# A change to a kernel

A Trainium2 kernel in raw Bass. Each change is traced through the code before it is run; then its result is given, and at the end why.

## The inputs

The reference program's inputs, by name, type and shape:

~~~text
L0_attn_a_hidden_states: float32 [2, 512, 512]
L0_attn_a_q_codes: int32 [512, 4096]
L0_attn_a_q_scales: float32 [4, 4096]
L0_attn_a_k_codes: int32 [512, 1024]
L0_attn_a_k_scales: float32 [4, 1024]
L0_attn_a_v_codes: int32 [512, 1024]
L0_attn_a_v_scales: float32 [4, 1024]
L0_attn_a_o_codes: int32 [4096, 512]
L0_attn_a_o_scales: float32 [32, 512]
L0_attn_b_Wq: float32 [512, 512]
L0_attn_b_Wk: float32 [512, 128]
L0_attn_b_Wv: float32 [512, 128]
L0_attn_b_Wo: float32 [512, 512]
L0_ffn_gate_w: float32 [8, 512]
L0_ffn_lora_A: float32 [8, 64, 512]
L0_ffn_lora_B: float32 [8, 512, 64]
~~~

## The kernel

This version passes the check below. Parts that the changes do not touch are left out, as marked.

~~~python
from contextlib import ExitStack
import numpy as np
import concourse.bass as bass
from concourse import mybir
F32 = mybir.dt.float32
F16 = mybir.dt.float16
BF16 = mybir.dt.bfloat16
I32 = mybir.dt.int32
U32 = mybir.dt.uint32
ALU = mybir.AluOpType
ACT = mybir.ActivationFunctionType
AX = mybir.AxisListType.X
P = 128
B, S, D = 2, 512, 512
TOK = B * S
NT = TOK // P
ST = S // P
KT = D // P
EPS = 1e-5
A_HEADS, KV_HEADS, A_HD = 32, 8, 128
GROUP = A_HEADS // KV_HEADS
B_HEADS, B_HD = 32, 16
B_ST = 4 * B_HD
B_VD = B_HD + 1
# ... lines 25 to 54 left out
RING = [("q", 2), ("cc", 6), ("oo", 3),
# ... lines 56 to 63 left out
TAIL_BANK = {3: 6, 4: 5, 5: 1, 6: 6, 7: 4}
T_OFF = {0: 0, 1: S, 3: S + 3 * P, 2: 2 * S}
LN_BANK = {0: (0, 1, 0, 1, 6, 1, 6, 6), 2: (2, 3, 2, 3, 2, 3, 2, 3)}
XN_BANK = {1: (3, 2), 3: (4, 3)}
HALF = NT // 2
GATE_BANK = [(7, 4), (5, 7)]
MT_BANK = [2, 0]
PEAK_BANK = 5
CTX_BANK = 5
# ... lines 73 to 79 stand in the diff
EARLY = 5
B_MASK_W, B_MASK = 0, 2 * P
B_CONSTS = 3 * P
MAX_AT = 3 * B_HD
MAX_DN, MAX_W = 2.0 ** -15, -2.0 ** 15
LOADS = 10
LOTS = (("lora_a", "gate", "lora_b"), ("b_q", "b_kv", "b_o"))
WEIGHTS = LOTS[0] + LOTS[1]
W_COLS = {"lora_a": KT * EXPERTS * RANK, "lora_b": KT * D, "b_q": KT * D, "b_kv": KT * 2 * KV_HEADS * B_HD,
          "b_o": KT * D, "gate": KT * EXPERTS}
QUANT = ("q", "k", "v", "o")
QUANT_COLS = {"q": P, "k": P // 4, "v": P // 4, "o": P}
def set_place(q):
    return q % KV_HEADS, q // KV_HEADS
def step_bank(at):
    return 4 - 2 * (at % 2) if at < EARLY else 2 * (at % 2)
# ... lines 96 to 101 left out
def ring_holder(kind, k, place):
    i = ring_place(kind, k) - 4
    while i >= -28:
        held, back = RING[i % 28], i < 0
        before = held[0] in ("cc", "oo")
        if place == "start":
            there = not back and held[0] == "n"
        elif place == "first":
            there = held[0] == "n" if back else not before
        elif place == "last":
            there = back or held[0] != "n"
        elif place == "tail":
            there = held[0] != "n" if back else before
        else:
            there = True
        if there:
            return held[0], held[1], int(back)
        i -= 4
    return None
def build(nc, t_in, out):
    ctx = ExitStack()
    with ctx:
        def sb(name, shape, dt):
            return ctx.enter_context(nc.sbuf_tensor(name, shape, dt))
        def sem(name):
            return ctx.enter_context(nc.semaphore(name))
        banks = ctx.enter_context(nc.psum_tensor("bank", [P, 8, 512], F32))
        bank = [banks[:, i] for i in range(8)]
# ... lines 130 to 134 left out
        ident = sb("ident", [P, P], F32)
# ... lines 136 to 186 left out
        def sa(name, shape, dt):
            return a_ctx.enter_context(nc.sbuf_tensor(name, shape, dt))
# ... lines 189 to 200 left out
        wq_lo = sa("wq_lo", [P, KT, 512], F16)
        wkv_hi = sa("wkv_hi", [P, 2, KT, P], F16)
        wkv_lo = sa("wkv_lo", [P, 2, KT, P], F16)
        wo_hi = sa("wo_hi", [P, 2, GROUP, D], F16)
        wo_lo = sa("wo_lo", [P, 2, GROUP, D], F16)
# ... lines 206 to 209 left out
        q_hi = arena[:, 0:2048].bitcast(F16).rearrange("p (s n) -> p s n", s=8)
        q_lo = arena[:, 2048:4096].bitcast(F16).rearrange("p (s n) -> p s n", s=8)
        ctx_hi = arena[:, 4096:6144].bitcast(F16).rearrange("p (s n) -> p s n", s=8)
        ctx_lo = arena[:, 6144:8192].bitcast(F16).rearrange("p (s n) -> p s n", s=8)
        k_hi = arena[:, 8192:8704].bitcast(F16).rearrange("p (s n) -> p s n", s=B)
        k_lo = arena[:, 8704:9216].bitcast(F16).rearrange("p (s n) -> p s n", s=B)
        v_hi = arena[:, 9216:9728].bitcast(F16).rearrange("p (s n) -> p s n", s=B)
        v_lo = arena[:, 9728:10240].bitcast(F16).rearrange("p (s n) -> p s n", s=B)
        raw = {"lora_a": qcode_f.rearrange("p g n -> p (g n)"), "lora_b": qscale[:].rearrange("p g n -> p (g n)"),
               "gate": kvscale[:].rearrange("p i g n -> p (i g n)")[:, 0:W_COLS["gate"]],
               "b_kv": kvcode_f.rearrange("p i g n -> p (i g n)"), "b_q": ocode_f.rearrange("p g n -> p (g n)"),
               "b_o": oscale[:].rearrange("p g n -> p (g n)")}
# ... lines 222 to 224 left out
        qt_b = sb("qt_b", [P, B_HEADS // 2, TOK], F16)
        kt_b = sb("kt_b", [P, KV_HEADS, TOK], F16)
        bv = sb("bv", [P, NT, KV_HEADS * B_VD + P // GROUP - B_VD + 1], F32)
        ctx_b = sb("ctx_b", [P, NT, D], F32)
        hs = sb("hs", [P, 2, D], F32)
        mt_hi = sb("mt_hi", [P, 2, D], F16)
        mt_lo = sb("mt_lo", [P, 2, D], F16)
# ... lines 232 to 243 left out
        hidden = hidden_.enter_context(nc.sbuf_tensor("hidden", [P, NT, EXPERTS * RANK], F32))
        hidden_.close()
        stage = ExitStack()
        def staged(name, shape, dt):
            return stage.enter_context(nc.sbuf_tensor(name, shape, dt))
# ... lines 249 to 259 stand in the diff
        def key_bank(load):
            return bank[KEY_BANKS[load % 3]]
        def a_bank(i, s):
            return (s % 2, 0) if i == 3 else A_BANK[i]
        def a_rows(i, s):
# ... lines 265 to 274 left out
        w_scaled, whi_done, wlo_done = (sem(n) for n in ("w_scaled", "whi_done", "wlo_done"))
# ... lines 276 to 296 left out
        bq_ps, bkv_ps, bq_mul, bk_mul, bq_rot, bk_rot, bq_hi, bk_hi, bv_done, bq_lo, bk_lo = (
            sem(n) for n in ("bq_ps", "bkv_ps", "bq_mul", "bk_mul", "bq_rot", "bk_rot", "bq_hi", "bk_hi",
                             "bv_done", "bq_lo", "bk_lo"))
        bkept, zeros_done, stacks_set = (sem(n) for n in ("bkept", "zeros_done", "stacks_set"))
        d_mturn = [sem(f"d_mturn{c}") for c in range(2)]
        d_mrows = [[sem(f"d_mrows{c}{i}") for i in range(2)] for c in range(2)]
        d_q, d_k = ([sem(f"{n}{i}") for i in range(2)] for n in ("d_q", "d_k"))
        d_sel, bs_ps, bs_read, bsplit, bsplit_done, bk_ps, bexp, brden, bctxt_ps, bctxt, bctx_ps, bctx = (
            sem(n) for n in ("d_sel", "bs_ps", "bs_read", "bsplit", "bsplit_done", "bk_ps", "bexp", "brden", "bctxt_ps",
                             "bctxt", "bctx_ps", "bctx"))
# ... lines 307 to 323 left out
        def rows_landed(c, t):
            return 16 * (HALF * (c // 2) + t // 2 + 1)
        block = ctx.enter_context(nc.Block())
        N_CONST = 3
        @block.sync
        def _(sp):
            x_in = t_in["x"].rearrange("b s d -> (b s) d").rearrange("(t p) d -> p t d", p=P)
            sp.dma_start(scn, t_in["scales"]).then_inc(d_scale, 16)
            sp.dma_start(ident[:], t_in["ident"]).then_inc(d_ident, 16)
            for t in range(ST):
                sp.dma_start(x[:, t], x_in[:, t]).then_inc(d_x[t], 16)
            load_codes(sp, "q", 0)
            load_scales(sp, "q", 0)
            for dst, src in ((cos_a, "cos_a"), (sin_a, "sin_a"), (mask_f, "mask")):
                sp.dma_start(dst[:], t_in[src]).then_inc(d_const, 16)
            sp.dma_start(x[:, ST:NT, :], x_in[:, ST:NT, :]).then_inc(d_x[ST], 16)
            load_codes(sp, "o", 0)
            load_scales(sp, "o", 0)
            for dst, src in ((cos_b, "cos_b"), (sin_b, "sin_b")):
                sp.dma_start(dst[:], t_in[src]).then_inc(d_table, 16)
            sp.dma_start(sel_f[:], t_in["sel"]).then_inc(d_sel, 16)
            def turn_head(j, s, first):
                sp.wait_ge(plo_done, 32 * j + 4 * s + 4)
                if not (first and s < 2):
                    sp.wait_ge(ctx_ps, 8 * j + s - 1)
                sp.dma_start_transpose(p_turned[:, s % 2], p_row[:, s % 2].rearrange("p c n -> p (c n)")
# ... lines 350 to 352 left out
                    turn_head(j, s, j == 0)
            def turn_rows(c, t):
                sp.wait_ge(xt_done, NT * c + t + 1)
                sp.dma_start_transpose(xt[:, :, :, t * P:(t + 1) * P].rearrange("p i k n -> p (i k) n"),
# ... lines 357 to 389 stand in the diff
            for t in range(NT):
                sp.wait_ge(y_added, NT + B * ST + t + 1)
                sp.dma_start(o_out[:, t, :], x[:, t, :]).then_inc(d_out, 16)
            sp.wait_ge(d_out, 16 * NT)
        @block.gpsimd
        def _(pool):
# ... lines 396 to 402 left out
            def ln_rsqrt(c, t):
                pool.wait_ge(ln_stat, 3 * (NT * c + t) + 3)
                pool.tensor_tensor(rstd[:, t:t + 1], mv[:, t, 1:2], minus_half[:], ALU.pow).then_inc(ln_rstd, 1)
# ... lines 406 to 416 left out
            def deq_q(j, h, n):
                pool.wait_ge(q_code, j)
                pool.wait_ge(d_wscale["q"], 16 * j + 16)
                c = slice(h * P, (h + 1) * P)
# ... lines 421 to 502 left out
            ln_rsqrt(0, 0)
            ln_rsqrt(0, 1)
            first_product("k")
            ln_rsqrt(0, 2)
            ln_rsqrt(0, 3)
# ... lines 508 to 513 left out
            ln_rsqrt(0, ST)
            first_low("q2")
            rope_add(0, ("k", 0))
            ln_rsqrt(0, ST + 1)
# ... lines 518 to 520 left out
            ln_rsqrt(0, ST + 2)
# ... lines 522 to 524 left out
            ln_rsqrt(0, ST + 3)
# ... lines 526 to 534 left out
            def w_low(n, part, parts):
                pool.wait_ge(whi_done, WEIGHTS.index(n) + 1)
                w = W_COLS[n] // parts
                c = slice(part * w, (part + 1) * w)
                pool.tensor_tensor(w_lo[n][:, c], raw[n][:, c], w_hi[n][:, c], ALU.subtract).then_inc(wlo_done, 1)
            largest()
            ln_rsqrt(1, 0)
            ln_rsqrt(1, 1)
            w_low("lora_a", 0, 4)
            ln_rsqrt(1, 2)
            w_low("lora_a", 1, 4)
            w_low("lora_a", 2, 4)
            w_low("lora_a", 3, 4)
            w_low("gate", 0, 1)
            ln_rsqrt(1, ST - 1)
# ... lines 550 to 557 stand in the diff
                        pool.wait_ge(wfull_done, 2 * ph + t // HALF + 1)
                    pool.wait_ge(h_done, NT * ph + t + 1)
                    if t >= 2:
                        pool.wait_ge(mt_ps, 2 * NT * ph + t - 1)
                    pool.tensor_tensor(hs[:, t % 2].rearrange("p (e r) -> p e r", e=EXPERTS),
# ... lines 563 to 565 left out
                    if ph == 0 and t in between:
                        w_low(*between[t])
            pool.wait_ge(wlo_done, 9)
            pool.memset(m_stack[:].rearrange("p k c i n -> p (k c i n)").bitcast(F32), 0.0).then_inc(zeros_done, 1)
            pool.memset(max_dn[:], MAX_DN).then_inc(zeros_done, 1)
            pool.wait_ge(d_sel, 16)
            pool.tensor_tensor(sel[:], sel_f[:], one[:].broadcast_to([P, B_CONSTS]), ALU.mult).then_inc(zeros_done, 1)
            pool.memset(bv[:, :, 0:KV_HEADS * B_VD].rearrange("p t (h d) -> p t h d", d=B_VD)[:, :, :, B_HD:B_VD], 1.0
# ... lines 574 to 581 stand in the diff
            twice = float(np.full(2, MAX_W, np.float16).view(np.float32)[0])
            pool.memset(q_stack[:].rearrange("p i n -> p (i n)").bitcast(F32).rearrange(
                "p (g w) -> p g w", w=B_ST // 2)[:, :, MAX_AT // 2:], 0.0).then_inc(stacks_set, 1)
            pool.memset(k_stack[:].rearrange("p i n -> p (i n)").bitcast(F32).rearrange(
                "p (g w) -> p g w", w=B_ST // 2)[:, :, MAX_AT // 2:], twice).then_inc(stacks_set, 1)
            def keys_low(t):
                pool.wait_ge(bk_hi, t + 1)
                st = k_stack[:, t % 2].rearrange("p (h e a d) -> p h e a d", h=KV_HEADS, e=4, a=2)
# ... lines 590 to 596 left out
            def keys_rot(t):
                i2 = t % 2
                pool.wait_ge(bk_mul, t + 1)
                pool.tensor_tensor(rk1[:, i2], rk1[:, i2], rk2[:, i2], ALU.add).then_inc(bk_rot, 1)
            def queries_low(t):
                i2 = t % 2
                pool.wait_ge(bq_hi, t + 1)
                st = q_stack[:, i2].rearrange("p (h a e d) -> p h a e d", h=B_HEADS, a=2, e=2)
                pool.tensor_tensor(st[:, :, 1, 0], rq1[:, i2].rearrange("p (h d) -> p h d", d=B_HD), st[:, :, 0, 0],
                                   ALU.subtract).then_inc(bq_lo, 1)
            def b_split(q, c):
# ... lines 608 to 610 left out
                term = m_stack[:, q % 2, c].rearrange("p i (f n) -> p i f n", f=2)[:, :, :, MAX_AT:MAX_AT + 2]
                pool.wait_ge(bs_read, STEP_AT[(q,) + LAST_OF[c]] + 1)
                if q >= 2:
                    pool.wait_ge(d_mturn[c], 16 * (q - 1))
# ... lines 615 to 620 left out
            def b_keep(q, kt, loads):
                pool.wait_ge(bexp, LOADS * q + loads)
                home = GROUP * ((q + 1) % 2)
                block = pt[:, home:home + GROUP, T_OFF[kt]:T_OFF[kt] + P]
                pool.affine_select(block, block, [[0, GROUP], [1, P]], ALU.is_ge, 0.0, base=0, channel_multiplier=-1).then_inc(bkept, 1)
            for t in range(NT):
# ... lines 627 to 635 stand in the diff
                    b_split(0, 0)
            keys_low(NT - 1)
            b_split(1, 0)
            b_split(1, 1)
            for q in range(SETS):
                if q + 2 < SETS:
# ... lines 642 to 644 left out
                if q + 2 < SETS:
# ... lines 646 to 648 left out
            for t in range(NT):
                ln_rsqrt(3, t)
            weighted(1)
        @block.scalar
        def _(act):
            def ln_hi(c, t):
                act.wait_ge(xt_ps, NT * (c // 2) + t + 1)
                act.activation(xt_hi[:, :, t * P:(t + 1) * P],
                               bank[LN_BANK[c][t]][:].rearrange("p (k n) -> p k n", k=KT),
                               ACT.Copy, scale=X_UP).then_inc(xthi_done, 1)
            def row_hi(c, t):
# ... lines 660 to 662 left out
                act.activation(rows[:, t % 2, 0], bank[XN_BANK[c][t % 2]][:], ACT.Copy, scale=X_UP).then_inc(xthi_done, 1)
# ... lines 664 to 671 left out
            def first_codes(name):
# ... lines 673 to 677 left out
                else:
                    h = slice(int(name[1]) * P, (int(name[1]) + 1) * P)
# ... lines 680 to 683 left out
            def first_high(name):
# ... lines 685 to 691 left out
                else:
                    h = slice(int(name[1]) * P, (int(name[1]) + 1) * P)
                    hi, w = wq_hi[:, :, h], qcode_f[:, :, h]
                act.activation(hi, w, ACT.Copy).then_inc(first_hi, 1)
# ... lines 696 to 720 left out
            def rope_hi(j, name):
# ... lines 722 to 724 left out
                act.activation((k_hi if kind == "k" else q_hi)[:, i], rt1[:, u % 2], ACT.Copy).then_inc(rothi_done, 1)
            def v_high(j, b):
                act.wait_ge(proj_ps, 12 * j + V_AT[b] + 1)
                act.activation(v_hi[:, b], bank[ring_bank("v", b)][:], ACT.Copy, scale=PROJ_DN
                               ).then_inc(vhi_done, 1)
            def a_exps(j, s):
                n = 8 * j + s
                act.wait_ge(smax_done, 4 * n + 4)
                act.activation(shift[:, s % 2], smax[:, s % 2], ACT.Copy, scale=c_score[:, 1:2]
                               ).then_inc(shift_done, 1)
                act.wait_ge(shift_done, n + 1)
                for i in PROB_ORDER:
                    c = A_ORDER.index(i)
                    act.activation(a_rows(i, s), a_rows(i, s), ACT.Exp, bias=shift[:, s % 2, c:c + 1], scale=c_score[:, 0:1],
# ... lines 739 to 749 stand in the diff
                        f, part, c = i % 2, i // 2 % 2, i // 4
                        act.activation(pt[:, home + 2 * c + f, part * S:(part + 1) * S], ps, ACT.Exp,
                                       scale=c_score_b[:, 0:1]).then_inc(bexp, 1)
                    else:
                        f = i - 8
                        act.activation(pt[:, home + f:home + f + 3:2, 2 * S:TRI], ps.rearrange("p (c n) -> p c n", c=2),
# ... lines 756 to 762 stand in the diff
                    act.wait_ge(d_turned[s % 2], 64 * j + 16 * (s // 2))
                for i in PROB_ORDER:
                    c = A_ORDER.index(i)
                    act.activation(p_row[:, s % 2, HI_AT[i]:HI_AT[i] + P_STEP * i + 1:P_STEP], turned_back(i, s),
                                   ACT.Copy, scale=rden[:, s % 2, c:c + 1]).then_inc(phi_done, 1)
            def ctx_high(j, kind, s):
                act.wait_ge(ctx_ps, 8 * j + s + 1)
                act.activation(ctx_hi[:, s], bank[ring_bank(kind, s)][:], ACT.Copy, scale=1.0 / P_UP
# ... lines 771 to 861 left out
            def w_scale(n):
                i = WEIGHTS.index(n)
                act.wait_ge(invw_done[i // 3], 1)
                act.activation(raw[n], raw[n], ACT.Copy, scale=inv_w[:, i:i + 1]).then_inc(w_scaled, 1)
            def w_high(n):
                act.wait_ge(w_scaled, WEIGHTS.index(n) + 1)
                act.activation(w_hi[n][:], raw[n], ACT.Copy).then_inc(whi_done, 1)
# ... lines 869 to 881 left out
            beside = [(w, n) for n in LOTS[1] for w in (w_scale, w_high)]
            def m_high(m, src_scale):
                act.wait_ge(mt_ps, m + 1)
                act.activation(mt_hi[:, m % 2], bank[MT_BANK[m % 2]][:],
                               ACT.Copy, scale=src_scale).then_inc(mthi_done, 1)
            def gate_exp(ph, h):
                ts = slice(h * HALF, (h + 1) * HALF)
                act.wait_ge(dif_done, 2 * ph + h + 1)
                act.activation(ex[:, ts], dif[:, ts], ACT.Exp, scale=c_gate[:, 0:1]).then_inc(ex_done, 1)
            def h_out(ph, t):
                act.wait_ge(h_ps, NT * ph + t + 1)
                act.activation(hidden[:, t], bank[t % 2][:], ACT.Copy).then_inc(h_done, 1)
            def experts(ph):
                c = 1 + 2 * ph
                m0 = ph * 2 * NT
                for t in range(3):
                    h_out(ph, t)
                    row_hi(c, 5 + t)
                for t in range(3, NT - 1):
# ... lines 901 to 916 stand in the diff
                i2 = t % 2
                act.wait_ge(bk_mul, t + 1)
                act.activation(heads_v(bv, t), bank[6 + t % 2][:, P:2 * P].rearrange("p (h d) -> p h d", d=B_HD),
                               ACT.Copy, scale=PROJ_DN_B).then_inc(bv_done, 1)
                act.wait_ge(bq_rot, t + 1)
                if t >= 2:
                    act.wait_ge(d_q[t % 2], 16 * (t // 2))
                st = q_stack[:, i2].rearrange("p (h a e d) -> p h a e d", h=B_HEADS, a=2, e=2)
                rq = rq1[:, i2].rearrange("p (h d) -> p h d", d=B_HD).unsqueeze(2)
                act.activation(st[:, :, 0], rq.broadcast_to([P, B_HEADS, 2, B_HD]), ACT.Copy).then_inc(bq_hi, 1)
                act.wait_ge(bk_rot, t + 1)
                if t >= 2:
                    act.wait_ge(d_k[t % 2], 16 * (t // 2))
                st = k_stack[:, i2].rearrange("p (h e a d) -> p h e a d", h=KV_HEADS, e=4, a=2)
                rk = rk1[:, i2].rearrange("p (h d) -> p h d", d=B_HD).unsqueeze(2)
                act.activation(st[:, :, :, 0], rk.broadcast_to([P, KV_HEADS, 4, B_HD]), ACT.Copy).then_inc(bk_hi, 1)
# ... lines 933 to 938 left out
            for q in range(SETS + 2):
                if q < SETS:
                    b_exps(q, range(LOADS - 2))
                if 1 <= q <= SETS:
                    b_ctx_out(q - 1)
                if q < SETS:
# ... lines 945 to 956 left out
        def _(pe):
# ... lines 958 to 961 left out
            def ln_t(c, t):
# ... lines 963 to 965 left out
                for k in range(KT):
                    mm = pe.transpose(bank[LN_BANK[c][t]][:, k * P:(k + 1) * P],
                                      xn[:, t % 2, k * P:(k + 1) * P], ident[:])
                mm.then_inc(xt_ps, 1)
            def keep_busy(k, n):
                for _ in range(n):
                    pe.matmul(bank[k][:, 0:S - P], mask_w[:, 0:P], mask_w[:, 0:S - P], start=True, stop=True)
            pe.wait_ge(d_ident, 16)
            pe.wait_ge(amaxq_done, 4)
            pe.transpose(bank[2][0:4, 0:P], amax_q[:], ident[:]).then_inc(redq, 1)
# ... lines 976 to 984 left out
            def ring_wait(j, kind, k, place):
# ... lines 986 to 988 left out
                name, i, back = held
                if name in ("c", "cc"):
                    pe.wait_ge(ctx_done, 8 * (j - back - (name == "cc")) + i + 1)
                elif name in ("o", "oo"):
                    pe.wait_ge(o_added, NT * (j - back - (name == "oo")) + i + 1)
                elif name == "n":
                    pe.wait_ge(proj_read, 12 * (j - back + 1) + PROJ_AT[i] + 1)
                else:
                    pe.wait_ge(proj_read, 12 * (j - back) + PROJ_AT[name, i] + 1)
            def project(j, kind, s, place):
# ... lines 999 to 1012 left out
                if kind == "v":
                    for t in range(ST):
                        c0 = (b * ST + t) * P
                        for g in range(KT):
                            mm = three(o_ap[:, t * P:(t + 1) * P], xt_hi[:, g, c0:c0 + P], xt_lo[:, g, c0:c0 + P],
                                       wkv_hi[:, 1, g], wkv_lo[:, 1, g], g, KT)
                else:
                    for g in range(KT):
# ... lines 1021 to 1023 left out
                        mm = three(o_ap[:], a_hi, a_lo, xt_hi[:, g, cols], xt_lo[:, g, cols], g, KT)
                mm.then_inc(proj_ps, 1)
            def scores(j, s, first, zeros_to=None):
# ... lines 1027 to 1033 left out
                for i in A_ORDER:
# ... lines 1035 to 1048 left out
                    mm = pe.matmul(o_ap, q_lo[:, s, qs], k_hi[:, b, 0:w], start=False, stop=True)
                    if i != 0:
                        mm.then_inc(s_ps, 1)
            def a_pv(j, kind, s, ring_j, place):
# ... lines 1053 to 1058 left out
                for kt in range(ST):
# ... lines 1060 to 1067 left out
                    mm = pe.matmul(o_ap, v_lo[:, b, vs], hi, start=False, stop=(kt == ST - 1))
                mm.then_inc(ctx_ps, 1)
            def a_out(j, half, kind, t, ring_j, place):
# ... lines 1071 to 1074 left out
                pe.wait_ge(ctx_done, 8 * j + GROUP * (b + 1))
                ts = slice((t % ST) * P, (t % ST + 1) * P)
                for hh in range(GROUP):
                    mm = three(bank[ring_bank(kind, t)][:], ctx_hi[:, b * GROUP + hh, ts],
                               ctx_lo[:, b * GROUP + hh, ts], wo_hi[:, half, hh], wo_lo[:, half, hh], hh, GROUP)
                mm.then_inc(o_ps, 1)
            def tail_out(t, heads):
# ... lines 1082 to 1086 left out
                pe.wait_ge(ctx_done, 8 * j + GROUP * b + heads[-1] + 1)
                ts = slice((t % ST) * P, (t % ST + 1) * P)
                for hh in heads:
                    mm = three(bank[TAIL_BANK[t]][:], ctx_hi[:, b * GROUP + hh, ts], ctx_lo[:, b * GROUP + hh, ts],
                               wo_hi[:, 1, hh], wo_lo[:, 1, hh], hh, GROUP)
                if heads[-1] == GROUP - 1:
                    mm.then_inc(o_ps, 1)
# ... lines 1094 to 1203 left out
            def turn(m, src, ready, count):
                pe.wait_ge(ready, count)
                if m >= 2:
                    pe.wait_ge(mt_done, m - 1)
                bk = bank[MT_BANK[m % 2]]
                for k in range(KT):
                    mm = pe.transpose(bk[:, k * P:(k + 1) * P], src[:, k * P:(k + 1) * P], ident[:])
                mm.then_inc(mt_ps, 1)
            def second(m, name):
                wh = w_hi[name][:].rearrange("p (k n) -> p k n", k=KT)
                wl = w_lo[name][:].rearrange("p (k n) -> p k n", k=KT)
                pe.wait_ge(mt_done, m + 1)
                if m >= 2:
                    pe.wait_ge(y_added, m - 1)
                for k in range(KT):
                    ks = slice(k * P, (k + 1) * P)
                    mm = three(bank[y_bank(m)][:], mt_hi[:, m % 2, ks], mt_lo[:, m % 2, ks], wh[:, k], wl[:, k], k, KT)
                mm.then_inc(y_ps, 1)
            def wide(out_ap, t, name, n, ks=range(KT)):
                wh = w_hi[name][:].rearrange("p (k n) -> p k n", k=KT)
                wl = w_lo[name][:].rearrange("p (k n) -> p k n", k=KT)
                ts = slice(t * P, (t + 1) * P)
                for k in ks:
                    mm = three(out_ap, xt_hi[:, k, ts], xt_lo[:, k, ts], wh[:, k], wl[:, k], k, KT)
                return mm
            def experts(ph):
                c = 1 + 2 * ph
                m0, f0 = ph * 2 * NT, ph * NT
                if ph == 0:
                    pe.wait_ge(wlo_done, 5)
                    pe.wait_ge(o_added, NT * (KV_HEADS - 1) + 3)
                for t in range(NT):
                    if t == NT - 1 and ph == 0:
                        pe.wait_ge(redw[1], 3)
                        pe.transpose(bank[PEAK_BANK][:, P:P + 3], w_peaks[0:3], ident[0:3, 0:3]).then_inc(redw[1], 1)
# ... lines 1239 to 1241 left out
                    if t == NT - 3 and ph == 0:
                        pe.wait_ge(amaxw_done[1], 3)
                        pe.transpose(bank[PEAK_BANK][0:3, 0:P], amax_w[:, 3:6], ident[:]).then_inc(redw[1], 1)
# ... lines 1245 to 1250 left out
                    wide(bank[GATE_BANK[ph][t // HALF]][:, e0:e0 + EXPERTS], t, "gate", EXPERTS).then_inc(g_ps, 1)
# ... lines 1252 to 1257 left out
                if ph == 0:
                    pe.wait_ge(wlo_done, 9)
# ... lines 1260 to 1270 left out
            def b_mask(out_at):
                for n in range(2):
                    w = B_MASK_W + n * P
                    m = B_MASK + n * P // 2
                    for f in range(2):
                        rows = slice(f * P // 2, (f + 1) * P // 2)
                        mm = pe.matmul(out_at[f][:, n * P // 2:(n + 1) * P // 2], sel[rows, w:w + P],
                                       sel[rows, m:m + P // 2], start=False, stop=(n == 1))
                return mm
            def b_scores(q, c, i):
                j, b = set_place(q)
                at = STEP_AT[q, c, i]
                if j == 0 and i == 3 and c == 0:
                    for i2 in range(2):
                        pe.wait_ge(d_q[i2], 16 * ST // 2 * (b + 1))
                        pe.wait_ge(d_k[i2], 16 * ST // 2 * (b + 1))
                if at >= 2:
                    pe.wait_ge(bs_read, at - 1)
                pieces = {1: ((0, 1, 0), (1, 1, 2 * P)), 2: ((c, 2, P), (c, 0, 0)), 3: ((c, 3, 0),)}[i]
                for pair, ti, o in pieces:
                    for f in range(2):
                        rows = slice(f * P // 2, (f + 1) * P // 2)
                        pe.matmul(bank[step_bank(at) + f][:, o:o + (ti + 1) * P],
                                  qt_b[rows, 2 * j + pair, b * S + ti * P:b * S + (ti + 1) * P],
                                  kt_b[rows, j, b * S:b * S + (ti + 1) * P], start=True, stop=False)
                    mm = b_mask([bank[step_bank(at) + f][:, o + ti * P:o + (ti + 1) * P] for f in range(2)])
                mm.then_inc(bs_ps, 1)
            def b_keys(q, step):
                j, b = set_place(q)
                load = LOADS * q + 2 * step
                heads = range(2)
                out_at = [key_bank(load + f) for f in heads]
                if load >= 2:
                    pe.wait_ge(bexp, load - 1)
                if step in (0, 2):
                    pe.wait_ge(d_mrows[step // 2][q % 2], 32 * (q // 2 + 1))
                if load == 0:
                    pe.wait_ge(bs_read, EARLY)
                if step == 4:
                    pieces = ((0, 2, 0), (1, 2, 2 * P))
                else:
                    c = step // 2
                    pieces = ((c, 1, 0), (c, 3, 3 * P)) if step % 2 else ((c, 0, 0),)
                for c, kt, o in pieces:
                    for f in heads:
                        rows = slice(f * P // 2, (f + 1) * P // 2)
                        mm = pe.matmul(out_at[f][:, o:o + S - kt * P], kt_b[rows, j, b * S + kt * P:b * S + (kt + 1) * P],
                                       qt_b[rows, 2 * j + c, b * S + kt * P:(b + 1) * S], start=True, stop=True)
                mm.then_inc(bk_ps, 2)
            pe.wait_ge(wlo_done, 9 + 4 + 2)
            def project_q(t, first=True, last=True):
# ... lines 1322 to 1325 left out
                mm = wide(bank[t % 2][:], t, "b_q", D, range(0 if first else KT // 2, KT if last else KT // 2))
                if last:
                    mm.then_inc(bq_ps, 1)
            def project_kv(t):
# ... lines 1330 to 1333 left out
                wide(bank[6 + t % 2][:, 0:2 * P], t, "b_kv", 2 * P).then_inc(bkv_ps, 1)
# ... lines 1335 to 1342 left out
            b_scores(0, 0, 3)
            project_q(NT - 1, last=False)
            b_scores(0, 0, 2)
            b_scores(0, BOTH, 1)
            project_q(NT - 1, first=False)
            b_scores(0, 1, 3)
            b_scores(0, 1, 2)
            project_kv(NT - 1)
            b_scores(1, 0, 3)
            pe.wait_ge(bq_mul, NT)
            b_scores(1, 0, 2)
            pe.wait_ge(bs_read, EARLY)
            keep_busy(CTX_BANK, 4)
            b_scores(1, BOTH, 1)
            keep_busy(CTX_BANK, 6)
            b_scores(1, 1, 3)
            pe.wait_ge(bv_done, NT)
            b_keys(0, 0)
            b_scores(1, 1, 2)
            keep_busy(CTX_BANK, 3)
            b_keys(0, 1)
# ... lines 1364 to 1371 stand in the diff
                    rows = slice(hh * P // GROUP, (hh + 1) * P // GROUP)
                    mm = pe.matmul(bank[CTX_BANK][rows, kt * P:S], bv[:, b * ST + kt, j * B_VD:j * B_VD + P // GROUP],
                                   pt[:, GROUP * ((quad + 1) % 2) + hh, T_OFF[kt]:T_OFF[kt] + w], start=(kt == 0),
                                   stop=(kt == ST - 1))
                if kt == ST - 1:
# ... lines 1377 to 1442 stand in the diff
        def _(dve):
            def power_of_two(value, inv, c, red, done, largest, steps):
                dve.wait_ge(red, steps)
                dve.tensor_scalar(value[:, c], largest, 1e-30, None, ALU.max).then_inc(red, 1)
# ... lines 1447 to 1461 left out
            def ln_norm(c, t):
# ... lines 1463 to 1465 left out
                elif t >= 2:
                    dve.wait_ge(xt_ps, NT * (c // 2) + t - 1)
                dve.wait_ge(ln_rstd, i + 1)
                to = bank[XN_BANK[c][t % 2]][:] if c % 2 else xn[:, t % 2]
                dve.tensor_scalar(to, x[:, t], mv[:, t, 0:1], rstd[:, t:t + 1], ALU.subtract,
# ... lines 1471 to 1500 left out
            dve.tensor_scalar(diag_q[:], ident[0:4, 0:4], top_q[:, 0:1], None, ALU.mult).then_inc(top_done, 1)
# ... lines 1502 to 1537 left out
            def rope(j, name):
# ... lines 1539 to 1544 left out
                ps = bank[ring_bank(*name, isinstance(j, int) and j == 0)]
                dve.tensor_tensor(rt2[0:h, u % 2], ps[h:P], sin_a[h:P], ALU.mult)
                dve.tensor_tensor(rt2[h:P, u % 2], ps[0:h], sin_a[0:h], ALU.mult)
                dve.tensor_tensor(rt1[:, u % 2], ps[:], cos_a[:], ALU.mult).then_inc(proj_read, 1)
# ... lines 1549 to 1595 left out
            def w_factors(lot):
# ... lines 1597 to 1607 left out
                dve.tensor_tensor(c_score_b[:, 0:1], p["b_q"], p["b_kv"], ALU.mult).then_inc(chain, 1)
                dve.tensor_tensor(c_out_b[:], p["b_kv"], p["b_o"], ALU.mult).then_inc(chain, 1)
# ... lines 1610 to 1743 left out
            def step(ins):
# ... lines 1745 to 1749 left out
            def gate_choice(ph, h):
                ts = slice(h * HALF, (h + 1) * HALF)
                tiles = range(h * HALF, (h + 1) * HALF)
                dve.wait_ge(g_ps, NT * ph + (h + 1) * HALF)
# ... lines 1754 to 1766 left out
            def gate_weights(ph, h):
                ts = slice(h * HALF, (h + 1) * HALF)
# ... lines 1769 to 1774 left out
                dve.tensor_tensor(wfull[:, ts], chosen[:, ts, 0], chosen[:, ts, 1], ALU.add).then_inc(wfull_done, 1)
# ... lines 1776 to 1814 left out
            def rope_products(src, o1, o2, t):
# ... lines 1816 to 1819 left out
                for a in range(2):
                    sn = sin_b[:, t % ST, a].unsqueeze(1)
                    dve.tensor_tensor(v2[:, :, a], s4[:, :, 1 - a], sn.broadcast_to([P, heads, H2]), ALU.mult)
                return dve.tensor_tensor(o1.rearrange("p (h d) -> p h d", d=H2),
                                         src.rearrange("p (h d) -> p h d", d=H2),
# ... lines 1825 to 1838 stand in the diff
                dve.wait_ge(bs_ps, at + 1)
                if q >= 2 and (c, i) in ((0, 3), (1, 3)):
                    dve.wait_ge(bsplit_done, 2 * (q - 2) + 2)
                if i == 2:
                    dve.tensor_reduce(smax_b[:, q % 2, c, :, 2], two[:, :, P:4 * P], AX, ALU.max)
                    last = dve.tensor_reduce(smax_b[:, q % 2, c, :, 0], two[:, :, 0:P], AX, ALU.max)
                elif i == 1:
                    last = dve.tensor_reduce(smax_b[:, q % 2, :, :, 1].rearrange("p c f -> p f c"),
                                             two.rearrange("p f (c n) -> p f c n", c=2), AX, ALU.max)
                else:
                    last = dve.tensor_reduce(smax_b[:, q % 2, c, :, i], two, AX, ALU.max)
                last.then_inc(bs_read, 1)
            def rope_q(t):
                dve.wait_ge(bq_ps, t + 1)
                if t >= 2:
                    dve.wait_ge(bq_lo, t - 1)
# ... lines 1855 to 1869 left out
            b_max(0, 0, 3)
            b_max(0, 0, 2)
            b_max(0, BOTH, 1)
            rope_q(NT - 1)
            b_max(0, 1, 3)
            b_max(0, 1, 2)
            rope_k(NT - 1)
            for c, i in SET_STEPS:
                b_max(1, c, i)
# ... lines 1879 to 1882 left out
            def out_add(t):
                y_add(NT + t, t, c_out_b)
                dve.wait_ge(y_added, NT + t + 1)
                ln_stats(3, t)
# ... lines 1887 to 1898 stand in the diff
                    out_add(0)
                if q == SETS - 1:
                    out_add(1)
                    m_both(NT + 2)
                if q == SETS:
                    dve.wait_ge(bexp, LOADS * SETS)
# ... lines 1905 to 1983 left out
        "b_q": tiles(a["L0_attn_b_Wq"]), "b_o": tiles(a["L0_attn_b_Wo"]),
        "b_kv": tiles(np.concatenate([a["L0_attn_b_Wk"], a["L0_attn_b_Wv"]], axis=1)),
# ... lines 1986 to 1996 left out
~~~

## The check

Each version is built for the chip and then run in the instruction-level simulator with its race detector on. The run must end, and the outputs must be finite and agree with the reference within bounds. A version can fail by a data race, a semaphore race, a deadlock, NaN or inf, wrong values, a read of memory that it has not written, or a refusal by the build. The simulator fills memory that was never written with NaN and refuses most reads of bytes that still belong to an earlier tile.

## Change 1, to the kernel above

~~~diff
--- before.py
+++ after.py
@@ -73,7 +73,12 @@
 SETS = 2 * KV_HEADS
 BOTH = 2
 SET_STEPS = ((0, 3), (0, 2), (BOTH, 1), (1, 3), (1, 2))
-B_STEPS = [(_q, _c, _i) for _q in range(SETS) for _c, _i in SET_STEPS]
+CTX_STEPS = SETS - 3
+B_STEPS = [(_q, _c, _i) for _q in range(2) for _c, _i in SET_STEPS]
+for _q in range(SETS - 1):
+    B_STEPS += [(_q + 2, _c, _i) for _c, _i in SET_STEPS[:4] if _q + 2 < SETS]
+    B_STEPS += [(_q - 2, "ctx", 0)] if _q >= 2 else []
+    B_STEPS += [(_q + 2, _c, _i) for _c, _i in SET_STEPS[4:] if _q + 2 < SETS]
 STEP_AT = {step: i for i, step in enumerate(B_STEPS)}
 LAST_OF = {0: (BOTH, 1), 1: (1, 2)}
 KEY_BANKS = (4, 6, 7)
@@ -249,11 +254,10 @@
         rq1 = staged("rq1", [P, 2, D], F32)
         rq2 = staged("rq2", [P, 2, D], F32)
         rk1, rk2 = (hs[:, 1, c0:c0 + 2 * P].rearrange("p (i n) -> p i n", i=2) for c0 in (0, 2 * P))
+        k_stack = staged("k_stack", [P, 2, KV_HEADS * 2 * B_ST], F16)
         q_stack = staged("q_stack", [P, 2, B_HEADS * B_ST], F16)
-        k_stack = staged("k_stack", [P, 2, KV_HEADS * 2 * B_ST], F16)
         stage.close()
         pt = sb("pt", [P, 8, TRI], F32)
-        ctx_t = hs[:, 0]
         rden_b = sb("rden_b", [P, ST, GROUP], F32)
         m_stack = sb("m_stack", [P, 2, 2, ST, P], F16)
         m_turned = rows
@@ -357,33 +361,48 @@
                                        rows[:, t % 2].rearrange("p i n -> p (i n)")).then_inc(d_rows[t % 2], 16)
             for t in range(NT):
                 turn_rows(1, t)
-            def turn_stacks(t):
-                ts = slice(t * P, (t + 1) * P)
+            def turn_queries(t):
                 sp.wait_ge(bq_lo, t + 1)
-                sp.dma_start_transpose(qt_b[:, :, ts], q_stack[:, t % 2]).then_inc(d_q[t % 2], 16)
+                sp.dma_start_transpose(qt_b[:, :, t * P:(t + 1) * P], q_stack[:, t % 2]).then_inc(d_q[t % 2], 16)
+            def turn_keys(t):
                 sp.wait_ge(bk_lo, t + 1)
-                sp.dma_start_transpose(kt_b[:, :, ts], k_stack[:, t % 2]).then_inc(d_k[t % 2], 16)
+                sp.dma_start_transpose(kt_b[:, :, t * P:(t + 1) * P], k_stack[:, t % 2]).then_inc(d_k[t % 2], 16)
             def turn_max(q, c):
-                j, b = set_place(q)
                 sp.wait_ge(bsplit_done, 2 * q + c + 1)
                 if q >= 2:
                     sp.wait_ge(d_mrows[c][q % 2], 32 * (q // 2))
-                sp.dma_start_transpose(m_turned[:, q % 2, c].rearrange("p (i n) -> p i n", n=P), m_stack[:, q % 2, c].rearrange("p i n -> p (i n)")
-                                       ).then_inc(d_mturn[c], 16)
+                sp.dma_start_transpose(m_turned[:, q % 2, c].rearrange("p (i n) -> p i n", n=P),
+                                       m_stack[:, q % 2, c].rearrange("p i n -> p (i n)")).then_inc(d_mturn[c], 16)
+            def place_max(q, c):
+                j, b = set_place(q)
                 sp.wait_ge(d_mturn[c], 16 * (q + 1))
                 for f in range(2):
                     two = slice(f * P // 2 + MAX_AT, f * P // 2 + MAX_AT + 2)
                     sp.dma_start(qt_b[two, 2 * j + c, b * S:(b + 1) * S], m_turned[two, q % 2, c]
                                  ).then_inc(d_mrows[c][q % 2], 16)
             sp.wait_ge(stacks_set, 2)
-            for t in range(NT):
-                turn_stacks(t)
-                if t >= NT - 3:
-                    turn_max((t - NT + 3) // 2, (t - NT + 3) % 2)
+            for t in range(NT - 2):
+                turn_queries(t)
+                turn_keys(t)
+            turn_queries(NT - 2)
+            turn_max(0, 0)
+            place_max(0, 0)
+            turn_max(0, 1)
+            turn_keys(NT - 2)
+            place_max(0, 1)
+            turn_max(1, 0)
+            turn_queries(NT - 1)
+            place_max(1, 0)
             turn_max(1, 1)
+            turn_keys(NT - 1)
+            place_max(1, 1)
+            turn_max(2, 0)
             for q in range(2, SETS):
-                for c in range(2):
-                    turn_max(q, c)
+                turn_max(q, 1)
+                place_max(q, 0)
+                if q + 1 < SETS:
+                    turn_max(q + 1, 0)
+                place_max(q, 1)
             for t in range(NT):
                 turn_rows(3, t)
             o_out = out.rearrange("b s d -> (b s) d").rearrange("(t p) d -> p t d", p=P)
@@ -550,8 +569,7 @@
             for t in range(ST, NT):
                 ln_rsqrt(1, t)
                 w_low("lora_b", t - ST, 4)
-            between = {2 + i: ("b_q", i, 4) for i in range(4)}
-            between.update({6 + i: ("b_kv", i, 2) for i in range(2)})
+            between = {ST + i: ("b_q", i, 4) for i in range(4)}
             def weighted(ph):
                 for t in range(NT):
                     if t % HALF == 0:
@@ -574,8 +592,12 @@
                         ).then_inc(zeros_done, 1)
             pool.memset(bv[:, :, KV_HEADS * B_VD:], 0.0).then_inc(zeros_done, 1)
             weighted(0)
-            for t in range(ST):
-                ln_rsqrt(2, t)
+            ln_rsqrt(2, 0)
+            w_low("b_kv", 0, 2)
+            ln_rsqrt(2, 1)
+            w_low("b_kv", 1, 2)
+            ln_rsqrt(2, 2)
+            ln_rsqrt(2, 3)
             for t in range(ST, NT):
                 w_low("b_o", t - ST, 4)
                 ln_rsqrt(2, t)
@@ -627,9 +649,9 @@
                 queries_rot(t)
                 if t:
                     keys_low(t - 1)
-                keys_rot(t)
                 if t == NT - 1:
                     b_split(0, 1)
+                keys_rot(t)
                 queries_low(t)
                 if t == NT - 2:
                     pool.wait_ge(zeros_done, 5)
@@ -739,11 +761,14 @@
                                    accum_out=bank[3][:, SUMS_AT + c:SUMS_AT + c + 1]).then_inc(exp_done, 1)
             def b_exps(q, which):
                 home = GROUP * ((q + 1) % 2)
-                if q == 1:
-                    for i in range(2):
-                        act.wait_ge(d_q[i], 16 * HALF)
-                        act.wait_ge(d_k[i], 16 * HALF)
                 for i in which:
+                    if q == 1 and i == 0:
+                        act.wait_ge(bq_lo, NT)
+                        act.wait_ge(d_k[0], 16 * HALF)
+                    if q == 1 and i == 4:
+                        act.wait_ge(d_q[0], 16 * HALF)
+                        act.wait_ge(d_q[1], 16 * HALF)
+                        act.wait_ge(d_k[1], 16 * HALF)
                     act.wait_ge(bk_ps, LOADS * q + i + 1)
                     ps = key_bank(LOADS * q + i)
                     if i < 8:
@@ -756,7 +781,7 @@
                                        ACT.Exp, scale=c_score_b[:, 0:1]).then_inc(bexp, 1)
             def b_ctx_out(quad):
                 act.wait_ge(bctxt_ps, quad + 1)
-                act.activation(ctx_t, bank[CTX_BANK][:], ACT.Copy).then_inc(bctxt, 1)
+                act.activation(hs[:, quad % 2], bank[CTX_BANK][:], ACT.Copy).then_inc(bctxt, 1)
             def probs_high(j, s, first=False):
                 act.wait_ge(rden_done, 8 * j + s + 1)
                 if not (first and s < 2):
@@ -901,16 +926,13 @@
                     h_out(ph, t)
                     if t == 3:
                         gate_exp(ph, 0)
-                    if ph == 0 and t > HALF:
-                        w, n = beside[t - HALF - 1]
-                        w(n)
                 m_high(m0, PROJ_DN_B)
                 gate_exp(ph, 1)
                 h_out(ph, NT - 1)
                 for t in range(1, NT):
                     m_high(m0 + t, PROJ_DN_B)
-                    if ph == 0 and t < 5:
-                        w, n = beside[t + 1]
+                    if ph == 0 and t < NT - 1:
+                        w, n = beside[t - 1]
                         w(n)
             experts(0)
             def stack_high(t):
@@ -1364,8 +1386,10 @@
             def b_pv(quad, kt):
                 j, b = set_place(quad)
                 if kt == 0:
-                    if quad:
-                        pe.wait_ge(bctx, quad)
+                    if 0 < quad <= CTX_STEPS:
+                        pe.wait_ge(bctxt, quad)
+                    elif quad:
+                        pe.wait_ge(bctx, quad - CTX_STEPS)
                 pe.wait_ge(bkept, ST * quad + kt + 1)
                 w = S - kt * P
                 for hh in range(GROUP):
@@ -1377,66 +1401,72 @@
                     mm.then_inc(bctxt_ps, 1)
             def b_ctx_turn(quad):
                 pe.wait_ge(bctxt, quad + 1)
+                to, turned = bank[CTX_BANK], bctx_ps
+                if quad < CTX_STEPS:
+                    at = STEP_AT[quad, "ctx", 0]
+                    pe.wait_ge(bs_read, at - 1)
+                    to, turned = bank[step_bank(at)], bs_ps
                 for t in range(ST):
-                    mm = pe.transpose(bank[CTX_BANK][:, t * P:(t + 1) * P], ctx_t[:, t * P:(t + 1) * P], ident[:])
-                mm.then_inc(bctx_ps, 1)
+                    mm = pe.transpose(to[:, t * P:(t + 1) * P], hs[:, quad % 2, t * P:(t + 1) * P], ident[:])
+                mm.then_inc(turned, 1)
             for q in range(SETS + 2):
                 here = q < SETS
                 ahead2 = q + 2 < SETS
                 back = 1 <= q <= SETS
-                if ahead2:
-                    b_scores(q + 2, 0, 3)
                 if here and q:
                     b_keys(q, 0)
-                if q >= 2:
+                if q - 2 >= CTX_STEPS:
                     b_ctx_turn(q - 2)
-                if q == SETS - 2:
-                    pe.wait_ge(bs_read, len(B_STEPS))
-                    turn(NT, ctx_b[:, 0], bctx, KV_HEADS)
-                    turn(NT + 1, ctx_b[:, 1], bctx, KV_HEADS)
                 if q == SETS + 1:
                     second(NT + 3, "b_o")
                 if ahead2:
-                    b_scores(q + 2, 0, 2)
+                    b_scores(q + 2, 0, 3)
+                if back:
+                    b_pv(q - 1, 0)
                 if here and q:
                     b_keys(q, 1)
-                if back:
-                    b_pv(q - 1, 0)
                 if ahead2:
-                    b_scores(q + 2, BOTH, 1)
-                if here:
-                    b_keys(q, 2)
-                if q == SETS - 2:
-                    pe.wait_ge(wlo_done, 9 + 4 + 2 + 4)
-                    second(NT, "b_o")
+                    b_scores(q + 2, 0, 2)
                 if q == SETS - 1:
                     second(NT + 1, "b_o")
                 if back:
                     b_pv(q - 1, 1)
+                if here:
+                    b_keys(q, 2)
                 if ahead2:
-                    b_scores(q + 2, 1, 3)
-                if here:
-                    b_keys(q, 3)
-                if q == 0:
-                    keep_busy(CTX_BANK, 3)
+                    b_scores(q + 2, BOTH, 1)
                 if back:
                     b_pv(q - 1, 2)
                     b_pv(q - 1, 3)
+                if here:
+                    b_keys(q, 3)
+                if ahead2:
+                    b_scores(q + 2, 1, 3)
+                if q == 0:
+                    keep_busy(CTX_BANK, 3)
+                if 0 <= q - 2 < CTX_STEPS:
+                    b_ctx_turn(q - 2)
+                if q == SETS - 2:
+                    turn(NT, ctx_b[:, 0], bs_read, len(B_STEPS))
+                    turn(NT + 1, ctx_b[:, 1], bs_read, len(B_STEPS))
                 if ahead2:
                     b_scores(q + 2, 1, 2)
                 if here:
                     b_keys(q, 4)
+                if q == SETS - 2:
+                    pe.wait_ge(wlo_done, 9 + 4 + 2 + 4)
+                    second(NT, "b_o")
                 if q == 0:
                     keep_busy(CTX_BANK, 4)
                 if q == SETS - 1:
-                    turn(NT + 2, ctx_b[:, 2], bctx, KV_HEADS)
+                    turn(NT + 2, ctx_b[:, 2], bs_read, len(B_STEPS))
                 if q == SETS:
-                    turn(NT + 3, ctx_b[:, 3], bctx, KV_HEADS)
+                    turn(NT + 3, ctx_b[:, 3], bs_read, len(B_STEPS))
                     second(NT + 2, "b_o")
-            turn(NT + ST, ctx_b[:, ST], bctx, SETS)
+            turn(NT + ST, ctx_b[:, ST], bctx, SETS - CTX_STEPS)
             for t in range(ST, NT):
                 if t + 1 < NT:
-                    turn(NT + t + 1, ctx_b[:, t + 1], bctx, SETS)
+                    turn(NT + t + 1, ctx_b[:, t + 1], bctx, SETS - CTX_STEPS)
                 second(NT + t, "b_o")
             experts(1)
         @block.vector
@@ -1825,14 +1855,21 @@
                                          cs.broadcast_to([P, 2 * heads, H2]), ALU.mult)
             def b_ctx(quad):
                 j, b = set_place(quad)
-                ps = bank[CTX_BANK][:].rearrange("p (t h d) -> p t h d", t=ST, h=GROUP)
-                dve.wait_ge(bctx_ps, quad + 1)
+                step = quad < CTX_STEPS
+                k = CTX_BANK
+                if step:
+                    at = STEP_AT[quad, "ctx", 0]
+                    k = step_bank(at)
+                    dve.wait_ge(bs_ps, at + 1)
+                else:
+                    dve.wait_ge(bctx_ps, quad - CTX_STEPS + 1)
+                ps = bank[k][:].rearrange("p (t h d) -> p t h d", t=ST, h=GROUP)
                 dve.reciprocal(rden_b[:], ps[:, :, :, B_HD]).then_inc(brden, 1)
                 dve.wait_ge(brden, quad + 1)
                 dve.tensor_tensor(ctx_b[:, b * ST:(b + 1) * ST, j * GROUP * B_HD:(j + 1) * GROUP * B_HD].rearrange(
                                       "p t (h d) -> p t h d", d=B_HD),
                                   ps[:, :, :, 0:B_HD], rden_b[:].unsqueeze(3).broadcast_to([P, ST, GROUP, B_HD]),
-                                  ALU.mult).then_inc(bctx, 1)
+                                  ALU.mult).then_inc(bs_read if step else bctx, 1)
             def b_max(q, c, i):
                 at = STEP_AT[q, c, i]
                 two = banks[:, step_bank(at):step_bank(at) + 2]
@@ -1887,12 +1924,12 @@
             for q in range(SETS + 2):
                 ahead2 = q + 2 < SETS
                 if ahead2:
-                    b_max(q + 2, 0, 3)
+                    for c, i in SET_STEPS[:4]:
+                        b_max(q + 2, c, i)
                 if q >= 2:
                     b_ctx(q - 2)
                 if ahead2:
-                    for c, i in SET_STEPS[1:]:
-                        b_max(q + 2, c, i)
+                    b_max(q + 2, *SET_STEPS[4])
                 if q == SETS - 2:
                     m_both(NT)
                     m_both(NT + 1)
~~~

### Trace

1. Hunks in order.
 - `B_STEPS`: 13 "ctx" entries, `CTX_STEPS` = 13; touches `STEP_AT`, `step_bank`, `bs_ps`, `bs_read`.
 - `k_stack` and `q_stack` swap places under `pt`; `ctx_t` goes.
 - SP: `turn_stacks` and `turn_max` are split, with a new interleaving.
 - Pool: `b_q` lows at t=4..7, `b_kv` lows after `weighted(0)`; `b_split(0, 1)` before `keys_rot`.
 - ACT: finer waits in `b_exps` at q=1; `hs[:, quad % 2]` as context buffer; `beside` at t=1..6.
 - PE: new `b_pv` waits, `b_ctx_turn` into step banks, reordered loop, `turn` waits on `bs_read`.
 - DVE: `b_ctx` follows the step bank and increments `bs_read`; four maxima now stand before it.

2. Step list. Sets 0 and 1 take indices 0..9. q=0 adds 10..14 (set 2), q=1 adds 15..19 (set 3). q=2 adds 20..23 (set 4), ctx 0 at 24, (4,1,2) at 25. q=13 ends with (15,1,2) at 91, and q=14 adds only ctx 12 at 92. The length is 93. PE at trip q issues four `b_scores(q + 2, ...)`, then `b_ctx_turn(q - 2)` if q-2 < 13, then the fifth. DVE runs four `b_max`, `b_ctx(q - 2)`, the fifth. Both follow the list. At q=14 there are no scores and ctx 12 is alone on both. Counts agree.

3. Can a transpose into a step bank overwrite unread scores? ctx 0 has at=24, bank 0, and waits `bs_read >= 23`, so steps 0..22 are read, including 22 in banks 0/1. Step 25 uses 2/3 and waits 24; step 26 uses 0/1 and waits 25, which `b_ctx(0)` gives with its final multiply, the second reader of the bank. The reciprocal is covered by `brden`. Closed.

4. CTX_BANK 5. `b_pv(quad, 0)` for quad 1..13 waits `bctxt >= quad`: ACT has copied the previous context, and that context is transposed elsewhere. Quad 14 waits `bctx >= 1`: `b_ctx(13)` has read bank 5, where `b_ctx_turn(13)` wrote at q=15 after `bctxt >= 14`. Quad 15 waits 2. `turn(NT + ST)` waits 3, meaning quads 13, 14, 15. The boundary at 13 is right.

5. `hs` reuse. ACT writes `hs[:, quad % 2]` after `bctxt_ps >= quad + 1`, from `b_pv(quad, 3)` in PE trip quad+1. The old reader, `b_ctx_turn(quad - 2)`, is in PE trip quad. The Trainium skill's TensorE page says matmuls start and complete in program order, so that increment covers the read. `hs[:, 1]` also holds `rk1`/`rk2`: its first context write is quad 1 in ACT trip 2. ACT passed `d_k[1] >= 64` in trip 1, which needs `turn_keys(7)`, which needs `bk_lo >= 8`; `rk2` is finished by `bk_rot`. No race.

6. Does the early `exp` of set 1 hit live stage bytes? `pt` has 8 heads of 1280 fp32, 5120 bytes each; q=0 uses heads 4..7 from byte 20480, past the stage. The stage is rq1 0..4096, rq2 ..8192, k_stack ..12288 (slot 0 ends at 10240), q_stack ..20480. Loads i=0..3 of q=1 write 0..4096 and 5120..9216: rq1, rq2, k_stack slot 0. `bq_lo >= 8` closes rq1, the earlier `bq_rot` rq2, and `d_k[0] >= 64` means the transposes of t=0,2,4,6 have landed. Load 4 writes 10240..12288, slot 1, and load 5 starts at 15360 in q_stack; before them stand `d_k[1]`, `d_q[0]`, `d_q[1]` at 64. Loads 8 and 9 come later. The swap is what makes the split waits exact.

7. SP prologue. `turn_max(0, 0)` waits split 1, issued by Pool at t=6. `turn_max(0, 1)` waits split 2, now in Pool t=7 after `keys_low(6)`. It needs `bs_read >= 5`, from `b_max(0, 1, 2)`, which stands before `rope_k(NT - 1)` on DVE and whose scores stand before `project_kv(NT - 1)` on PE. It needs nothing from `keys_rot(7)`. `turn_keys(6)` finds `bk_lo` 7. ACT at t=7 needs `d_q[1]` and `d_k[1]` at 48, from t=1,3,5, all issued earlier. `turn_max(1, 0)` waits split 3 after `keys_low(7)`. No cycle.

8. SP steady loop. `place_max(q, 1)` stands behind `turn_max(q + 1, 0)`, which needs scores (q+1, BOTH, 1) in PE trip q-1; its consumer `b_keys(q, 2)` is in trip q. `place_max(q, 0)` stands behind `turn_max(q, 1)`, scores of trip q-2. For c=0 the next transpose is issued after place(q,0) waited `16 * (q + 1)`, for c=1 after place(q,1), so no two increments of one `d_mturn` overlap. `m_turned` reuse at q=2 waits `d_mrows` 32. All transposes are on SP, one stream.

9. `qt_b`: late `turn_queries(6)` and `(7)` write tokens 768..1023, sets 0 and 1 use 0..511. Set 8 waits 64 on all four turn semaphores. Max rows are placed only after the last score step of their c is read. Separate bytes or ordered.

10. PE reorder. `b_pv(q-1, *)` needs Pool trip q-1, whose last split needs `b_scores(q + 1, 1, 2)` in PE trip q-1. `b_keys(q, 4)` needs `bexp` 10q+7, before `b_ctx_out(q - 1)` on ACT. ACT loads 8 and 9 need `b_pv(q-1, 3)`, issued before. The exact order in Pool lines 642 to 648 is left out; splits of q+2 and keeps of q fit in either order.

11. Tail. At q=14 `turn(NT)` waits 93, after `b_ctx_turn(12)` on PE; DVE gives it in `b_ctx(12)` before `m_both(NT)`. `second(NT)` comes before PE trip 15, and `b_ctx(13)` follows `out_add(0)`. At q=16 `b_pv(15, 0)` needs `b_ctx(14)`, behind `out_add(1)` and `m_both(NT + 2)`, both fed in PE trip 15. Forward only.

12. Weights. `beside[t - 1]` for t=1..6 gives all six once. Pool's `b_q` low at t=4 waits `whi_done` 4, from ACT t=2 with `mt_ps` 3, already met. `b_kv` waits 5, from t=4 with `mt_ps` 5; Pool has passed 6. `b_o` waits 6, from t=6 with `mt_ps` 7: turn 6 needs `mt_done` 5, which DVE gives before it can need `ln_rstd` of tile 4, as far as printed lines show. Totals 9, 15, 19 still match the PE waits.

13. Weighing. The riskiest new access is the `exp` of set 1 over k_stack slot 0, closed by `act.wait_ge(d_k[0], 16 * HALF)`; next is the context transpose in a step bank, closed by `pe.wait_ge(bs_read, at - 1)`. The remaining doubt is in left-out ordering around experts and the reuse of `raw` memory. The forecast is that the version passes.

Verdict before the run: it passes the check (chance of passing: 85 in 100).

### Result

The version passed the check. It also gave the right result on a Trainium2 chip.

## Why change 1 passed

A near version deadlocked:

~~~text
DeadlockException: Deadlock detected!
simulate(): machine quiescent with 49 timeline(s) still parked — deadlock:
  core 0 I-10191: parked on SemWait { wait: SyncWait { sync_type: semaphore, id: 215, ant_name: Some("bs_ps"), wait_mode: sem_ge_imm, wait_value: Some(30), wait_reg: None }, receive_overhead_ns: 11 }
  core 0 I-1386: parked on SemWait { wait: SyncWait { sync_type: semaphore, id: 216, ant_name: Some("bs_read"), wait_mode: sem_ge_imm, wait_value: Some(32), wait_reg: None }, receive_overhead_ns: 8 }
[cut]
~~~

From that version to this one:

~~~diff
--- before.py
+++ after.py
@@ -1402,12 +1402,12 @@
             def b_ctx_turn(quad):
                 pe.wait_ge(bctxt, quad + 1)
-                to = bank[CTX_BANK]
+                to, turned = bank[CTX_BANK], bctx_ps
                 if quad < CTX_STEPS:
                     at = STEP_AT[quad, "ctx", 0]
                     pe.wait_ge(bs_read, at - 1)
-                    to = bank[step_bank(at)]
+                    to, turned = bank[step_bank(at)], bs_ps
                 for t in range(ST):
                     mm = pe.transpose(to[:, t * P:(t + 1) * P], hs[:, quad % 2, t * P:(t + 1) * P], ident[:])
-                mm.then_inc(bctx_ps, 1)
+                mm.then_inc(turned, 1)
             for q in range(SETS + 2):
                 here = q < SETS
@@ -1857,7 +1857,12 @@
                 j, b = set_place(quad)
                 step = quad < CTX_STEPS
-                k = step_bank(STEP_AT[quad, "ctx", 0]) if step else CTX_BANK
+                k = CTX_BANK
+                if step:
+                    at = STEP_AT[quad, "ctx", 0]
+                    k = step_bank(at)
+                    dve.wait_ge(bs_ps, at + 1)
+                else:
+                    dve.wait_ge(bctx_ps, quad - CTX_STEPS + 1)
                 ps = bank[k][:].rearrange("p (t h d) -> p t h d", t=ST, h=GROUP)
-                dve.wait_ge(bctx_ps, quad + 1)
                 dve.reciprocal(rden_b[:], ps[:, :, :, B_HD]).then_inc(brden, 1)
                 dve.wait_ge(brden, quad + 1)
~~~

The easiest place to break was the numbering. From index 24 each context transpose of quads 0 to 12 takes a place in `B_STEPS`, so `STEP_AT` for later steps counts it, and `b_max` waits `bs_ps` for `at + 1`. The code's rule is that every list entry must raise `bs_ps` once and `bs_read` once. Here `mm.then_inc(turned, 1)`, with `turned` set to `bs_ps`, and `then_inc(bs_read if step else bctx, 1)` do that.

In the near version the transposes raised `bctx_ps`, while `b_ctx` is outside the shown difference in its increment. After ctx 0 at 24, `bs_ps` was one short. Step 25 was rescued when step 26 was issued, because PE may run two steps ahead.

ctx 1 is index 30. Scores through step 29 gave only 29, and `b_max(5, 1, 3)` wanted 30, which is likely I-10191. The next increment was step 31, whose scores need `bs_read` at 30, while DVE had given 29. That closes the PE and DVE cycle. I-1386, at `bs_read` 32, is likely Pool's split for set 5, `STEP_AT[5, 1, 2] + 1`, and so a bystander. The PE wait is not in the uncut lines.

In the passing version the transpose at 24 supplies the twenty-fifth `bs_ps`, so the scores at 29 supply the thirtieth and the transpose at 30 the thirty-first.

The trace in hindsight. The forecast was right. Steps 2 and 3 decided it: list order matches PE and DVE, 93 entries, and `bs_read` advances through the context step. Neither step says that `b_ctx_turn` must raise `bs_ps`, though the `at + 1` waits depend on it, so the near fault was covered only by "Counts agree". Step 10 left the order of Pool's split and keep open, and steps 11 and 12 leaned partly on unprinted conditions and experts code. The pass settles that these doubts cause no fault in this simulated run, and the separate chip result was right.

To carry over. When a new kind of step joins a list whose indices set semaphore waits, check that it raises both the produced and the consumed count exactly once. Follow the counts past the second new entry, since a two-deep run-ahead hid the first missing increment here.
